# A change to a kernel

A Trainium2 kernel in Tile. Each change is traced through the code before it is run; then its result is given, and at the end why.

## The inputs

From the reference program:

~~~python
kernel_name = 'mk_pixart_resid_d2_seqx_r8_7837e1'
~~~

The reference program's inputs, by name, type and shape:

~~~text
x: float32 [16, 128, 128]
cond_1024: float32 [16, 128]
ctx_1024: float32 [16, 77, 128]
L0_xcond_attn1_wq: float32 [128, 1024]
L0_xcond_attn1_wk: float32 [128, 1024]
L0_xcond_attn1_wv: float32 [128, 1024]
L0_xcond_attn1_wo: float32 [1024, 128]
L0_xcond_attn1_bo: float32 [128]
L0_xcond_attn2_wq: float32 [128, 1024]
L0_xcond_attn2_wk: float32 [128, 1024]
L0_xcond_attn2_wv: float32 [128, 1024]
L0_xcond_attn2_wo: float32 [1024, 128]
L0_xcond_attn2_bo: float32 [128]
L0_xcond_ff_w1: float32 [128, 1024]
L0_xcond_ff_b1: float32 [1024]
L0_xcond_ff_w2: float32 [512, 128]
L0_xcond_ff_b2: float32 [128]
L0_xcond_norm1_w: float32 [128, 256]
L0_xcond_norm1_b: float32 [256]
L0_xcond_norm2_w: float32 [128, 256]
L0_xcond_norm2_b: float32 [256]
L0_xcond_norm3_w: float32 [128, 256]
L0_xcond_norm3_b: float32 [256]
L0_ffn_sg: float32 [352, 128]
L0_ffn_su: float32 [352, 128]
L0_ffn_sd: float32 [128, 352]
L0_ffn_rg: float32 [7, 352, 128]
L0_ffn_ru: float32 [7, 352, 128]
L0_ffn_rd: float32 [7, 128, 352]
L0_ffn_wr: float32 [7, 128]
L0_ffn_rb: float32 [7]
L1_xcond_q_mu: float32 [1, 1, 128]
L1_xcond_q_logsig: float32 [1, 1, 128]
L1_xcond_lnkv_g: float32 [128]
L1_xcond_lnkv_b: float32 [128]
L1_xcond_lnq_g: float32 [128]
L1_xcond_lnq_b: float32 [128]
L1_xcond_lnm_g: float32 [128]
L1_xcond_lnm_b: float32 [128]
L1_xcond_lnp_g: float32 [128]
L1_xcond_lnp_b: float32 [128]
L1_xcond_wk: float32 [128, 128]
L1_xcond_bk: float32 [128]
L1_xcond_wv: float32 [128, 128]
L1_xcond_bv: float32 [128]
L1_xcond_wq: float32 [128, 128]
L1_xcond_bq: float32 [128]
L1_xcond_wu: float32 [128, 128]
L1_xcond_bu: float32 [128]
L1_xcond_w1: float32 [128, 128]
L1_xcond_b1: float32 [128]
L1_xcond_w2: float32 [128, 128]
L1_xcond_b2: float32 [128]
L1_ffn_w_gate: float32 [128, 8]
L1_ffn_b_gate: float32 [8]
L1_ffn_W1: float32 [8, 128, 512]
L1_ffn_b1: float32 [8, 512]
L1_ffn_W2: float32 [8, 512, 128]
L1_ffn_b2: float32 [8, 128]
~~~

## The kernel

This version passes the check below.

~~~python
import math
from contextlib import ExitStack
import concourse.bass as bass
import concourse.tile as tile
from concourse import mybir
from concourse._compat import with_exitstack
from concourse.ap import dram_disjoint_views
from concourse.masks import make_identity
F32 = mybir.dt.float32
I32 = mybir.dt.int32
AF = mybir.ActivationFunctionType
ALU = mybir.AluOpType
AX = mybir.AxisListType
PSUM = bass.MemoryType.PSUM
P = 128
B = 16
D = 128
NC = 77
H = 16
DH = 64
EX0 = 8
I0 = 352
EX1 = 8
M1 = 512
T_SLOTS = 3
LN_EPS = 1e-5
PARTS = ((0, 12), (12, 4))
WBUFS = 5
WT = 1156
IP = 384
def n_tiles(pairs, ne):
    return (pairs + ne * (P - 1)) // P
C_NORM = 0
C_FFB1 = 6
C_LNKV, C_LNQ, C_LNM = 14, 16, 18
C_BK, C_BV, C_BQ, C_B1S = 20, 21, 22, 23
N_COLS = 24
(R_BO1, R_BO2, R_FFB2, R_QMU, R_QLS, R_LNPG, R_LNPB, R_BU, R_B2S) = range(9)
R_COND = 9
R_SMALL = 25
N_ROWS = 25 * 128 + 23
@with_exitstack
def pixart_kernel(
    ctx: ExitStack,
    tc: tile.TileContext,
    x: bass.AP,
    ctx_tok: bass.AP,
    ctx_feat: bass.AP,
    cond_t: bass.AP,
    cols: bass.AP,
    rows: bass.AP,
    norm_w: bass.AP,
    attn_w: bass.AP,
    glu_w: bass.AP,
    moe0_w: bass.AP,
    slot_w: bass.AP,
    moe1_w: bass.AP,
    gate_w: bass.AP,
    out: bass.AP,
):
    nc = tc.nc
    V, S, G, PE = nc.vector, nc.scalar, nc.gpsimd, nc.tensor
    const = ctx.enter_context(tc.tile_pool(name="const", bufs=1))
    sm = ctx.enter_context(tc.tile_pool(name="sm", bufs=6))
    zp = ctx.enter_context(tc.tile_pool(name="zp", bufs=2))
    att_ctx = ExitStack()
    r = const.tile([P, B, D], F32, name="r")
    cols_sb = const.tile([P, N_COLS], F32, name="cols_sb")
    condT = const.tile([P, B], F32, name="condT")
    brow = const.tile([P, 9, D], F32, name="brow")
    srow = const.tile([P, 23], F32, name="srow")
    gluw = const.tile([P, 12, D], F32, name="gluw")
    slotw = const.tile([P, 6, D], F32, name="slotw")
    gatew = const.tile([P, 15], F32, name="gatew")
    wsh = const.tile([P, 3 * IP], F32, name="wsh")
    ccond = const.tile([B, D], F32, name="ccond")
    xr = x.rearrange("b s d -> s b d")
    dma = nc.sync.dma_start
    class Attention:
        def __init__(self, nm, es, groups, ebufs):
            self.nm, self.groups, self.ebufs = nm, groups, ebufs
            self.sb = es.enter_context(tc.tile_pool(name=f"att{nm}", bufs=2, reuse_waits="tile"))
            cross = [gi for ph, gi in groups if ph == 1]
            self.c0, n = cross[0] * GB, len(cross) * GB
            self.ctxT = self.sb.tile([P, n * NC], F32, name=f"ctxT{nm}", bufs=1)
            self.ksize = max(P if ph == 0 else NC for ph, gi in groups)
            self.w = {}
        def load_ctx(self):
            dma(out=self.ctxT, in_=ctx_feat[:, self.c0 * NC :][:, : self.ctxT.shape[1]])
        def load_w(self, k):
            self.w[k] = self.sb.tile([P, 2048], F32, name=f"wa{self.nm}_{k}", bufs=1)
            dma(out=self.w[k], in_=attn_w[k])
    GB = 2
    GT = GB * P
    NA = PARTS[0][1] // GB
    att = Attention("a", att_ctx, [(0, gi) for gi in range(B // GB)] + [(1, gi) for gi in range(NA)], 4)
    x0 = att.sb.tile([P, B, D], F32, name="x0", bufs=1)
    def load_x(b, n):
        dma(out=x0[:, b : b + n, :], in_=xr[:, b : b + n, :])
    normw = att.sb.tile([P, 6, D], F32, name="normw", bufs=1)
    load_x(0, 2)
    dma(out=cols_sb, in_=cols)
    dma(out=condT, in_=cond_t)
    dma(out=normw, in_=norm_w.rearrange("p (k d) -> p k d", d=D))
    att.load_w(0)
    att.load_w(1)
    dma(out=brow, in_=rows[0, 0 : 9 * D].partition_broadcast(P).rearrange("p (k d) -> p k d", d=D))
    dma(out=srow, in_=rows[0, R_SMALL * D : N_ROWS].partition_broadcast(P))
    for b in range(2, B, 2):
        load_x(b, 2)
    att.load_ctx()
    att.load_w(2)
    att.load_w(3)
    dma(out=gluw, in_=glu_w.rearrange("p (k d) -> p k d", d=D))
    dma(out=gatew, in_=gate_w)
    dma(out=wsh, in_=moe0_w[0:P, :])
    dma(out=slotw, in_=slot_w.rearrange("p (k d) -> p k d", d=D))
    dma(out=ccond, in_=rows[0, R_COND * D : (R_COND + B) * D].rearrange("(b d) -> b d", d=D))
    att.psS = att_ctx.enter_context(tc.tile_pool(name="psS", bufs=2, space=PSUM))
    att.psT = att_ctx.enter_context(tc.tile_pool(name="psT", bufs=2, space=PSUM))
    att.psM = att_ctx.enter_context(tc.tile_pool(name="psM", bufs=2, space=PSUM))
    dram = ctx.enter_context(tc.tile_pool(name="dram", bufs=1, space=bass.MemoryType.DRAM))
    zero_sb = zp.tile([P, 4, D], F32, name="zero_sb", tag="z")
    G.memset(zero_sb, 0.0)
    def scratch(nm, nt):
        z = dram.tile([nt * P, D], F32, name=f"sorted_z{nm}")
        y = dram.tile([nt * P, D], F32, name=f"sorted_y{nm}")
        for j in range(0, nt, 4):
            n = min(4, nt - j)
            dma(out=z[j * P : (j + n) * P, :].rearrange("(k p) d -> p k d", p=P), in_=zero_sb[:, :n, :])
        return z, y
    ident = const.tile([P, P], F32, name="ident")
    make_identity(nc, ident)
    def col(i, p=P):
        return cols_sb[:p, i : i + 1]
    ada_sc = const.tile([P, 3, B], F32, name="ada_sc")
    ada_sh = const.tile([P, 3, B], F32, name="ada_sh")
    for k in range(3):
        pe = att.psM.tile([P, 2, B], F32, name=f"ada{k}", tag="mm")
        for j in range(2):
            PE.matmul(pe[:, j, :], lhsT=normw[:, 2 * k + j, :], rhs=condT, start=True, stop=True)
        V.tensor_scalar(ada_sc[:, k, :], pe[:, 0, :], col(C_NORM + 2 * k), 1.0, ALU.add, ALU.add)
        V.tensor_scalar(ada_sh[:, k, :], pe[:, 1, :], col(C_NORM + 2 * k + 1), None, ALU.add)
    mhalf = const.tile([P, 4], F32, name="mhalf")
    G.memset(mhalf, -0.5)
    def small(nm, tag, p, n, lane):
        return sm.tile([P, 4], F32, name=f"{tag}{nm}", tag=f"{tag}{lane}", bufs=2 if type(lane) is int else 6)[:p, :n]
    def rsqrt(v, p, n, nm, lane):
        y = small(nm, "y", p, n, lane)
        G.tensor_tensor(y, v, mhalf[:p, :n], ALU.pow)
        return y
    def ln_stats(src, p, n, nm, lane=""):
        st = sm.tile([P, 4, 6], F32, name=f"st{nm}", tag=f"st{lane}", bufs=2 if type(lane) is int else 6)[:p, :n, :]
        for i in range(n):
            V.bn_stats(st[:, i, :], src[:, i, :])
        me, qe, mo, qo = (st[:, :, k] for k in (1, 2, 4, 5))
        dm, mean, q = (small(nm, k, p, n, lane) for k in ("dm", "mv", "qq"))
        if type(lane) is int:
            G.tensor_tensor(mean, me, mo, ALU.add)
            G.tensor_scalar(mean, mean, -0.5, None, ALU.mult)
        V.tensor_tensor(dm, me, mo, ALU.subtract)
        V.scalar_tensor_tensor(q, qe, D * LN_EPS, qo, ALU.add, ALU.add)
        V.scalar_tensor_tensor(dm, dm, 0.25, dm, ALU.mult, ALU.mult)
        V.scalar_tensor_tensor(q, q, 1.0 / D, dm, ALU.mult, ALU.add)
        rs = rsqrt(q, p, n, nm, lane)
        if type(lane) is int:
            G.tensor_tensor(mean, mean, rs, ALU.mult)
            return rs, mean
        V.tensor_tensor(mean, me, mo, ALU.add)
        V.tensor_scalar(mean, mean, 0.5, None, ALU.mult)
        return rs, mean
    def normalize(dst, src, rs, mean, n):
        for i in range(n):
            V.tensor_scalar(
                dst[:, i, :], src[:, i, :], mean[:, i : i + 1], rs[:, i : i + 1], ALU.subtract, ALU.mult
            )
    def scale_shift(dst, src, rs, nmr, n):
        for i in range(n):
            V.tensor_scalar(dst[:, i, :], src[:, i, :], rs[:, i : i + 1], nmr[:, i : i + 1], ALU.mult, ALU.add)
    def normalize_on(dst, src, rs, nmr, n, k):
        scale_shift(dst, src, rs, nmr, k)
        for i in range(k, n):
            S.activation(dst[:, i, :], src[:, i, :], AF.Identity, bias=nmr[:, i : i + 1], scale=rs[:, i : i + 1])
    def transpose_n(z, p, n, t):
        for i in range(n):
            PE.transpose(t[:, i, :p], z[:, i, :], ident[:p, :p])
        return t
    def row_add(ap, k, n):
        G.tensor_tensor(ap, ap, brow[:, k, :].unsqueeze(1).to_broadcast([P, n, D]), ALU.add)
    def attn_query_key(A, ph, gi):
        b0 = gi * GB
        nm = f"{A.nm}{ph}_{gi}"
        rg = r[:, b0 : b0 + GB, :]
        z = zp.tile([P, 4, D], F32, name=f"za{nm}", tag="z")[:, :GB, :]
        if ph == 0:
            xg = x0[:, b0 : b0 + GB, :]
            rs, mean = ln_stats(xg, P, GB, f"i{nm}", A.lane)
            normalize(rg, xg, rs, mean, GB)
        rs, mean = ln_stats(rg, P, GB, f"j{nm}", A.lane)
        normalize(z, rg, rs, mean, GB)
        row_add(rg, R_BO1 if ph == 0 else R_BO2, GB)
        t = transpose_n(z, P, GB, A.bank("t", [P, 4, P], f"ta{nm}"))
        hT = zp.tile([P, 512], F32, name=f"ha{nm}", tag="h")[:, :GT]
        for i in range(GB):
            b = b0 + i
            S.activation(
                hT[:, i * P : (i + 1) * P], t[:, i, :], AF.Identity,
                bias=ada_sh[:, ph, b : b + 1], scale=ada_sc[:, ph, b : b + 1],
            )
        nk = P if ph == 0 else NC
        kvT = hT if ph == 0 else A.ctxT[:, (b0 - A.c0) * NC : (b0 - A.c0 + GB) * NC]
        wqk, wvo = A.w[2 * ph], A.w[2 * ph + 1]
        qT = A.sb.tile([P, 8, GT], F32, name=f"q{nm}", tag="q")
        kT = A.sb.tile([P, 8, GB * A.ksize], F32, name=f"k{nm}", tag="k")
        for dst, src, w0, n in ((qT, hT, 0, GT), (kT, kvT, 1024, GB * nk)):
            for c in range(0, 8, 2):
                pq = A.bank("mm", [P, 2, 256], f"pq{nm}_{w0}_{c}")
                for j in range(2):
                    w = w0 + (c + j) * P
                    PE.matmul(pq[:, j, :n], lhsT=wqk[:, w : w + P], rhs=src, start=True, stop=True)
                S.copy(dst[:, c : c + 2, :n], pq[:, :, :n])
        return dict(b0=b0, nk=nk, qT=qT, kT=kT, kvT=kvT, w=wvo, nm=nm)
    def attn_value(A, st, i):
        nk, nm = st["nk"], f"{st['nm']}_{i}"
        st["v", i] = v = A.sb.tile([P, H, DH], F32, name=f"v{nm}", tag="v", bufs=4)
        for hh in range(2):
            pv = A.bank("mm", [P, 8, DH], f"pv{nm}_{hh}")
            PE.matmul(
                pv[:nk].rearrange("p h d -> p (h d)"), lhsT=st["kvT"][:, i * nk : (i + 1) * nk],
                rhs=st["w"][:, hh * 512 : (hh + 1) * 512], start=True, stop=True,
            )
            S.copy(v[:nk, hh * 8 : (hh + 1) * 8, :], pv[:nk])
    def scores(A, st, i, hg):
        nk, nm = st["nk"], f"{st['nm']}_{i}_{hg}"
        pairs = A.scores(nm)
        for j in range(4):
            for par in range(2):
                h0, c = par * DH, 4 * hg + j
                PE.matmul(
                    pairs[par // (2 // len(pairs))][:, par % (2 // len(pairs)), j * nk : (j + 1) * nk],
                    lhsT=st["qT"][h0 : h0 + DH, c, i * P : (i + 1) * P],
                    rhs=st["kT"][h0 : h0 + DH, c, i * nk : (i + 1) * nk],
                    start=True, stop=True,
                )
        n = 2 // len(pairs)
        out = []
        for k, ps in enumerate(pairs):
            pv = ps[:, :, : 4 * nk].rearrange("p a (j k) -> p a j k", k=nk)
            mx = sm.tile([P, 2, 4], F32, name=f"mx{nm}_{k}", tag=f"mx{A.lane}")[:, :n]
            V.tensor_reduce(mx, pv, AX.X, ALU.max)
            e = A.sb.tile([P, n, 4, A.ksize], F32, name=f"e{nm}_{k}", tag="e", bufs=A.ebufs)[:, :, :, :nk]
            V.tensor_tensor(e, pv, mx.unsqueeze(3).to_broadcast([P, n, 4, nk]), ALU.subtract)
            S.activation(e, e, AF.Exp, scale=1.0 / math.sqrt(DH))
            ri = sm.tile([P, 2, 4], F32, name=f"ri{nm}_{k}", tag=f"ri{A.lane}")[:, :n]
            V.tensor_reduce(ri, e, AX.X, ALU.add)
            V.reciprocal(ri, ri)
            G.tensor_tensor(e, e, ri.unsqueeze(3).to_broadcast([P, n, 4, nk]), ALU.mult)
            out += [e[:, a] for a in range(n)]
        return out
    def attend_t(A, st, i, hg, e):
        nk, nm = st["nk"], f"{st['nm']}_{i}_{hg}"
        out = []
        for par in range(2):
            t = A.bank("t", [P, 4, P], f"te{nm}_{par}")
            for j in range(4):
                PE.transpose(t[:nk, j, :], e[par][:, j, :], ident)
            eT = A.sb.tile([P, 4, P], F32, name=f"eT{nm}_{par}", tag="eT", bufs=4)
            (S.copy if par == 0 else V.tensor_copy)(eT[:nk], t[:nk])
            out.append(eT)
        return out
    def attend_v(A, st, i, hg, eT, oT):
        nk = st["nk"]
        po = A.bank("mm", [P, 4, P], f"po{st['nm']}_{i}_{hg}")
        for j in range(4):
            for par in range(2):
                PE.matmul(
                    po[par * DH : (par + 1) * DH, j, :], lhsT=st["v", i][:nk, 8 * hg + 2 * j + par, :],
                    rhs=eT[par][:nk, j, :], start=True, stop=True,
                )
        (S.copy if hg == 0 else V.tensor_copy)(oT[:, 4 * hg : 4 * hg + 4, :], po)
    def attn_project(A, st, i, oT):
        b = st["b0"] + i
        y = A.bank("mm", [P, D], f"ya{st['nm']}_{i}")
        for c in range(8):
            PE.matmul(
                y, lhsT=oT[:, c, :], rhs=st["w"][:, 1024 + c * D : 1024 + (c + 1) * D],
                start=(c == 0), stop=(c == 7),
            )
        V.tensor_tensor(r[:, b, :], y, r[:, b, :], ALU.add)
    def attentions(A):
        groups = A.groups
        units = [(n, i) for n in range(len(groups)) for i in range(GB)]
        states = {}
        def prepare(n):
            if n < len(groups):
                states[n] = attn_query_key(A, *groups[n])
                for i in range(GB):
                    attn_value(A, states[n], i)
        prepare(0)
        e_next = [scores(A, states[0], 0, hg) for hg in range(2)]
        late = None
        for n, (g, i) in enumerate(units):
            st, e = states[g], e_next
            if i == 0:
                prepare(g + 1)
            if n + 1 < len(units):
                g1, i1 = units[n + 1]
                e_next = [scores(A, states[g1], i1, hg) for hg in range(2)]
            oT = A.sb.tile([P, 8, P], F32, name=f"oT{A.nm}{g}_{i}", tag="oT")
            eT = [attend_t(A, st, i, hg, e[hg]) for hg in range(2)]
            if late:
                attn_project(A, *late)
            for hg in range(2):
                attend_v(A, st, i, hg, eT[hg], oT)
            late = (st, i, oT)
            if n + 1 == len(units):
                attn_project(A, *late)
            yield
    def glu_prologue(g):
        rg = r[:, 4 * g : 4 * g + 4, :]
        rs, mean = ln_stats(rg, P, 4, f"gl{g}", "")
        z = zp.tile([P, 4, D], F32, name=f"zgl{g}", tag="z")
        normalize(z, rg, rs, mean, 4)
        xg = zp.tile([P, 4, D], F32, name=f"xg{g}", tag="x")
        dma(out=xg, in_=xr[:, 4 * g : 4 * g + 4, :])
        t = transpose_n(z, P, 4, lane(g, [P, 4, P], f"tgl{g}"))
        hT = zp.tile([P, 512], F32, name=f"hg{g}", tag="h")
        for i in range(4):
            b = 4 * g + i
            V.tensor_scalar(
                hT[:, i * P : (i + 1) * P], t[:, i, :], ada_sc[:, 2, b : b + 1], ada_sh[:, 2, b : b + 1],
                ALU.mult, ALU.add,
            )
        row_add(rg, R_FFB2, 4)
        G.tensor_tensor(rg, rg, xg, ALU.add)
        return hT
    def token_major(y, lhs, rhs, n):
        for t in range(4):
            for c in range(n):
                PE.matmul(
                    y[:, t, :], lhsT=lhs(c)[:, t * P : (t + 1) * P], rhs=rhs(c),
                    start=(c == 0), stop=(c == n - 1),
                )
    att.lane = ""
    att.bank = lambda tag, shape, nm: (att.psT if tag == "t" else att.psM).tile(shape, F32, name=nm, tag=tag)
    att.scores = lambda nm: [att.psS.tile([P, 2, 512], F32, name=f"s{nm}", tag="s")]
    for _ in attentions(att):
        pass
    att_ctx.close()
    pools = {}
    stage = ExitStack()
    def psum(es, nm, bufs):
        pools[nm] = es.enter_context(tc.tile_pool(name=f"ps{nm}{len(pools)}", bufs=bufs, space=PSUM, reuse_waits="tile"))
    psum(ctx, "x", 1)
    psum(stage, "wide", 2)
    psum(stage, "lane", 2)
    psum(stage, "b", 3)
    def lane(g, shape, nm):
        if "b" in pools:
            return pools["lane" if g < 3 else "b"].tile(shape, F32, name=nm, tag="t")
        return pools["lane"].tile(shape, F32, name=nm, tag=f"mm{g}")
    def wide(nm):
        return pools["wide"].tile([P, 512], F32, name=nm, tag="s")
    def result(shape, nm):
        return pools["x"].tile(shape, F32, name=nm, tag="x")
    ph = ctx.enter_context(tc.tile_pool(name="ph", bufs=2, reuse_waits="tile"))
    wt = ctx.enter_context(tc.tile_pool(name="wt", bufs=WBUFS, reuse_waits="tile"))
    rt = ctx.enter_context(tc.tile_pool(name="rt", bufs=1, reuse_waits="tile"))
    def glu_body(g, hT, bank, result):
        u = [ph.tile([P, 512], F32, name=f"u{g}_{c}", tag="act", bufs=5) for c in range(4)]
        for c in range(4):
            ps = {}
            for j in (1, 0):
                ps[j] = bank([P, 512], f"glu{g}_{c}_{j}")
                PE.matmul(ps[j], lhsT=gluw[:, 4 * j + c, :], rhs=hT, start=True, stop=True)
            ge = ph.tile([P, 512], F32, name=f"ge{g}_{c}", tag="gate")
            S.activation(ge, ps[1], AF.Gelu, bias=col(C_FFB1 + 4 + c))
            V.scalar_tensor_tensor(u[c], ps[0], col(C_FFB1 + c), ge, ALU.add, ALU.mult)
        y = result([P, 4, D], f"yg{g}")
        token_major(y, lambda c: u[c], lambda c: gluw[:, 8 + c, :], 4)
        rg = r[:, 4 * g : 4 * g + 4, :]
        V.tensor_tensor(rg, y, rg, ALU.add)
    def one_hot_max(lg, ne, nm, oh, lane):
        m = small(nm, "m", P, 4, lane)
        V.tensor_reduce(m, lg, AX.X, ALU.max)
        V.tensor_tensor(oh, lg, m.unsqueeze(2).to_broadcast([P, 4, ne]), ALU.is_equal)
        desc = srow[:, 23 - ne : 23].unsqueeze(1).to_broadcast([P, 4, ne])
        V.tensor_tensor(oh, oh, desc, ALU.mult)
        f = small(nm, "f", P, 4, lane)
        V.tensor_reduce(f, oh, AX.X, ALU.max)
        V.tensor_tensor(oh, oh, f.unsqueeze(2).to_broadcast([P, 4, ne]), ALU.is_equal)
        return m
    def router(i, zT, w0, ne, bias0, nm):
        pl = lane(i, [P, 4, 8], f"pl{nm}")
        for t in range(4):
            PE.matmul(pl[:, t, :ne], lhsT=zT[:, t * P : (t + 1) * P], rhs=gatew[:, w0 : w0 + ne], start=True, stop=True)
        lg = sm.tile([P, 4, 8], F32, name=f"lg{nm}", tag=f"lg{i}", bufs=1)[:, :, :ne]
        V.tensor_tensor(lg, pl[:, :, :ne], srow[:, bias0 : bias0 + ne].unsqueeze(1).to_broadcast([P, 4, ne]), ALU.add)
        return lg
    slots = rt.tile([P, B, D], F32, name="slots")
    before = rt.tile([P, P], F32, name="before")
    G.memset(before, 1.0)
    G.affine_select(
        out=before, in_=before, compare_op=ALU.is_gt, fill=0.0, base=0, pattern=[[1, P]], channel_multiplier=-1
    )
    ones = rt.tile([P, P], F32, name="ones")
    G.memset(ones, 1.0)
    NTM = n_tiles(2 * PARTS[0][1] * P, EX0 - 1)
    tile0 = rt.tile([P, NTM], F32, name="tile0")
    G.iota(tile0, pattern=[[P, NTM]], base=0, channel_multiplier=0, allow_small_or_imprecise_dtypes=True)
    w_issue = []
    class Routed:
        def __init__(self, kind, part, ne, nk, w, w0):
            self.nm = nm = f"{kind}{part}_"
            self.ws, self.then = [], None
            self.part, self.ne, self.nk, self.w, self.w0 = part, ne, nk, w, w0
            self.b0, self.nb = PARTS[part]
            nb = self.nb
            self.nt = n_tiles(nk * nb * P, ne)
            self.sz, self.sy = scratch(nm, self.nt)
            self.z = slots[:, self.b0 : self.b0 + nb, :]
            self.oh = self.tile([P, nk, nb, ne], "oh")
            self.any = self.tile([P, nb + 1, ne], "any")
            self.cum = self.tile([P, nb + 1, ne], "cum")
            self.wk = self.tile([P, nk, nb], "wk")
            V.memset(self.any[:, nb, :], 0.0)
            V.memset(self.cum[:, 0, :], 0.0)
        def tile(self, shape, tag, dt=F32):
            return rt.tile(shape, dt, name=f"{tag}{self.nm}", tag=f"{tag}{self.part}")
        def group(self, i):
            return slice(4 * i, 4 * i + 4)
        def normed(self, i, nm):
            g = self.b0 // 4 + i
            rg = r[:, 4 * g : 4 * g + 4, :]
            rs, mean = ln_stats(rg, P, 4, nm, g)
            z = self.z[:, self.group(i), :]
            scale_shift(z, rg, rs, mean, 4)
            t = transpose_n(z, P, 4, lane(g, [P, 4, P], f"t{nm}"))
            zT = rt.tile([P, 512], F32, name=f"zT{nm}", tag="zT", bufs=3)
            S.copy(zT, t.rearrange("p a b -> p (a b)"))
            return zT
        def count(self, i):
            for b in range(4 * i, 4 * i + 4):
                V.tensor_tensor(self.cum[:, b + 1, :], self.cum[:, b, :], self.any[:, b, :], ALU.add)
        def sort(self):
            nm, ne, nk, nt, nb = self.nm, self.ne, self.nk, self.nt, self.nb
            pr = lane(self.b0 // 4, [P, nb + 1, ne], f"rank{nm}")
            PE.matmul(pr, lhsT=before, rhs=self.any, start=True, stop=False)
            PE.matmul(pr, lhsT=ones, rhs=self.cum, start=False, stop=True)
            ci = rt.tile([P, ne], I32, name=f"ci{nm}", tag="ci")
            V.tensor_scalar(ci, pr[:, nb, :], float(P - 1), None, ALU.add)
            V.tensor_scalar(ci, ci, 7, 7, ALU.logical_shift_right, ALU.logical_shift_left)
            sc = [rt.tile([P, 16], F32, name=f"sc{nm}{k}", tag=f"sc{k}") for k in range(4)]
            for t in sc:
                V.memset(t[:, :8], 0.0)
            V.tensor_copy(sc[0][:, 8 : 8 + ne], ci)
            for k in range(3):
                V.tensor_tensor(
                    sc[k + 1][:, 8 : 8 + ne], sc[k][:, 8 : 8 + ne], sc[k][:, 8 - (1 << k) : 8 + ne - (1 << k)], ALU.add
                )
            ends, starts = sc[3][:, 8 : 8 + ne], sc[3][:, 7 : 7 + ne]
            past = rt.tile([P, NTM, 8], F32, name=f"past{nm}", tag="past")[:1, :nt, :ne]
            V.tensor_tensor(
                past, tile0[:1, :nt].unsqueeze(2).to_broadcast([1, nt, ne]),
                ends[:1].unsqueeze(1).to_broadcast([1, nt, ne]), ALU.is_ge,
            )
            te = rt.tile([1, NTM], F32, name=f"te{nm}", tag="te")[:, :nt]
            V.tensor_reduce(te, past, AX.X, ALU.add)
            self.row = self.tile([1, nt], "row", I32)
            V.tensor_scalar(te, te, float(ne - 1), float(P), ALU.min, ALU.mult)
            V.tensor_scalar(self.row, te, float(self.w0), None, ALU.add)
            at = rt.tile([P, nb, ne], F32, name=f"at{nm}", tag="at")
            V.tensor_tensor(at, pr[:, :nb, :], starts.unsqueeze(1).to_broadcast([P, nb, ne]), ALU.add)
            V.tensor_tensor(self.oh, self.oh, at.unsqueeze(1).to_broadcast([P, nk, nb, ne]), ALU.mult)
            sl = rt.tile([P, nk, nb], F32, name=f"sl{nm}", tag="sl")
            V.tensor_reduce(sl, self.oh, AX.X, ALU.add)
            self.slot = self.tile([P, nk * nb], "slot", I32)
            V.tensor_copy(self.slot, sl.rearrange("p k b -> p (k b)"))
        def weights(self):
            j = len(self.ws)
            if j == self.nt:
                if self.then:
                    self.then.weights()
                return
            w = wt.tile([P, WT], F32, name=f"w{self.nm}{j}", tag="w")
            with tc.issue_after(w_issue[-1]) if w_issue else ExitStack():
                row = nc.sync.value_load(
                    self.row[0:1, j : j + 1], min_val=self.w0, max_val=self.w0 + (self.ne - 1) * P
                )
                w_issue.append(dma(out=w[:, : self.w.shape[1]], in_=self.w[bass.ds(row, P), :]).ins)
            self.ws.append(w)
        def scatter(self):
            nb = self.nb
            views = dram_disjoint_views(self.sz, self.nk * nb)
            for n in range(self.nk * nb):
                G.indirect_dma_start(
                    out=views[n], out_offset=bass.IndirectOffsetOnAxis(ap=self.slot[:, n : n + 1], axis=0),
                    in_=self.z[:, n % nb, :], in_offset=None,
                )
        def tiles(self, up, down):
            nt, zs, zT, acts = self.nt, {}, {}, {}
            while len(self.ws) < min(WBUFS - 1, nt):
                self.weights()
            def turn(j, t):
                if j % 4 == 0:
                    n = min(4, nt - j)
                    zs[0] = rt.tile([P, 4, D], F32, name=f"zs{self.nm}{j}", tag="zs", bufs=2)
                    dma(
                        out=zs[0][:, :n, :],
                        in_=self.sz[j * P : (j + n) * P, :].rearrange("(k p) d -> p k d", p=P),
                    )
                PE.transpose(t, zs[0][:, j % 4, :], ident)
                zT[j] = ph.tile([P, P], F32, name=f"zTn{self.nm}{j}", tag="zTn", bufs=3)
                S.copy(zT[j], t)
            def finish(j):
                y = pools["x"].tile([P, D], F32, name=f"yn{self.nm}{j}", tag="x")
                ys = ph.tile([P, D], F32, name=f"ys{self.nm}{j}", tag="ysn", bufs=4)
                down(self.ws[j], acts[j], y, ys)
                self.weights()
                nc.scalar.dma_start(out=self.sy[j * P : (j + 1) * P, :], in_=ys)
            turn(0, pools["x"].tile([P, P], F32, name=f"tn{self.nm}", tag="x"))
            for j in range(nt + 1):
                steps = up(self.ws[j], zT[j], f"{self.nm}{j}") if j < nt else None
                if steps:
                    spare = next(steps)
                if j + 1 < nt:
                    turn(j + 1, spare)
                if steps:
                    acts[j] = next(steps)
                if j >= 1:
                    finish(j - 1)
        def combine(self, i):
            for b in range(4 * i, 4 * i + 4):
                for k in range(self.nk):
                    yb = ph.tile([P, D], F32, name=f"yg{self.nm}{b}_{k}", tag="ygn", bufs=4)
                    n = k * self.nb + b
                    G.indirect_dma_start(
                        out=yb, out_offset=None, in_=self.sy,
                        in_offset=bass.IndirectOffsetOnAxis(ap=self.slot[:, n : n + 1], axis=0),
                    )
                    rb = r[:, self.b0 + b, :]
                    V.scalar_tensor_tensor(rb, yb, self.wk[:, k, b : b + 1], rb, ALU.mult, ALU.add)
    def moe0_route(R, i):
        nm, gs, g = f"{R.nm}{i}", R.group(i), R.b0 // 4 + i
        zT = R.normed(i, nm)
        ne = EX0 - 1
        lg = router(g, zT, 0, ne, 0, nm)
        m1 = one_hot_max(lg, ne, f"a{nm}", R.oh[:, 0, gs, :], g)
        oh1, oh2 = R.oh[:, 0, gs, :], R.oh[:, 1, gs, :]
        lg2 = sm.tile([P, 4, 8], F32, name=f"lg2{nm}", tag=f"lg2{g}", bufs=1)[:, :, :ne]
        V.scalar_tensor_tensor(lg2, oh1, -3e38, lg, ALU.mult, ALU.add)
        m2 = one_hot_max(lg2, ne, f"b{nm}", oh2, g)
        V.tensor_tensor(R.any[:, gs, :], oh1, oh2, ALU.add)
        R.count(i)
        th = small(nm, "th", P, 4, g)
        V.tensor_tensor(th, m1, m2, ALU.subtract)
        S.activation(th, th, AF.Tanh, scale=0.5)
        V.tensor_scalar(R.wk[:, 0, gs], th, 0.5, 0.5, ALU.mult, ALU.add)
        V.tensor_scalar(R.wk[:, 1, gs], th, -0.5, 0.5, ALU.mult, ALU.add)
        return zT
    def silu_gate(a, gate, up, nm, n):
        th = ph.tile([P, 512], F32, name=f"th{nm}", tag="gate")[:, :n]
        S.activation(th, gate, AF.Tanh, scale=0.5)
        gs = ph.tile([P, 512], F32, name=f"gs{nm}", tag="gate2")[:, :n]
        V.scalar_tensor_tensor(gs, th, 1.0, gate, ALU.add, ALU.mult)
        V.scalar_tensor_tensor(a, gs, 0.5, up, ALU.mult, ALU.mult)
    def moe0_shared(R, i, zT):
        g = R.b0 // 4 + i
        a = [ph.tile([P, 512], F32, name=f"ma{g}_{c}", tag="act", bufs=5) for c in range(3)]
        for c in range(3):
            ps = [wide(f"gu{g}_{c}_{j}") for j in range(2)]
            for j in range(2):
                w = j * IP + c * P
                PE.matmul(ps[j], lhsT=wsh[:, w : w + P], rhs=zT, start=True, stop=True)
            silu_gate(a[c], ps[0], ps[1], f"s{g}_{c}", 512)
        y = pools["x"].tile([P, 4, D], F32, name=f"ym{g}", tag="x")
        token_major(y, lambda c: a[c], lambda c: wsh[:, 2 * IP + c * D : 2 * IP + (c + 1) * D], 3)
        rg = r[:, 4 * g : 4 * g + 4, :]
        V.tensor_tensor(rg, y, rg, ALU.add)
    def moe0_up(w, zT, nm):
        ps = []
        for j in range(2):
            ps.append(wide(f"gu{nm}_{j}"))
            for c in range(3):
                k = j * IP + c * P
                PE.matmul(ps[j][:, c * P : (c + 1) * P], lhsT=w[:, k : k + P], rhs=zT, start=True, stop=True)
            if j == 0:
                yield ps[0][:, IP:]
        a = ph.tile([P, IP], F32, name=f"a{nm}", tag="acts", bufs=4)
        silu_gate(a, ps[0][:, :IP], ps[1][:, :IP], nm, IP)
        yield a
    def moe0_down(w, a, y, ys):
        for c in range(3):
            PE.matmul(
                y, lhsT=a[:, c * P : (c + 1) * P], rhs=w[:, 2 * IP + c * D : 2 * IP + (c + 1) * D],
                start=(c == 0), stop=(c == 2),
            )
        S.copy(ys, y)
    W_K, W_V, W_Q, W_U, W_1, W_2 = range(6)
    SC = math.sqrt(D)
    def work(g, nm, shape=(P, 512)):
        return slp.tile(list(shape), F32, name=nm, tag=f"w{g}", bufs=2)
    def slot_context(g):
        b0, n = 4 * g, 4 * NC
        cg = slp.tile([NC, 4, D], F32, name=f"ctx{g}", tag="ctx")
        with tc.issue_after(w_issue[-1]):
            dma(out=cg, in_=ctx_tok.rearrange("b n d -> n b d")[:, b0 : b0 + 4, :])
        rs, mean = ln_stats(cg, NC, 4, f"c{g}", g)
        z = work(g, f"zc{g}", [P, 4, D])[:NC]
        scale_shift(z, cg, rs, mean, 4)
        t = transpose_n(z, NC, 4, lane(g, [P, 4, P], f"tc{g}"))
        xT = work(g, f"hc{g}")[:, :n]
        V.tensor_scalar(
            xT.rearrange("p (b n) -> p b n", n=NC), t[:, :, :NC], col(C_LNKV), col(C_LNKV + 1), ALU.mult, ALU.add
        )
        pk = lane(g, [P, 512], f"pk{g}")
        PE.matmul(pk[:, :n], lhsT=slotw[:, W_K, :], rhs=xT, start=True, stop=True)
        V.tensor_scalar(skT[:, b0 * NC : b0 * NC + n], pk[:, :n], col(C_BK), -SC, ALU.add, ALU.mult)
        pv = lane(g, [P, 512], f"pvs{g}")
        PE.matmul(pv[:, :n], lhsT=slotw[:, W_V, :], rhs=xT, start=True, stop=True)
        vT = work(g, f"vT{g}")[:, :n]
        V.tensor_scalar(vT, pv[:, :n], col(C_BV), None, ALU.add)
        pu = lane(g, [P, 4, D], f"pu{g}")
        for i in range(4):
            PE.matmul(pu[:NC, i, :], lhsT=vT[:, i * NC : (i + 1) * NC], rhs=slotw[:, W_U, :], start=True, stop=True)
        V.tensor_tensor(
            vu[:, b0 : b0 + 4, 0:D], pu[:NC], brow[:NC, R_BU, :].unsqueeze(1).to_broadcast([NC, 4, D]), ALU.add
        )
    def slot_prologue():
        G.memset(vu[:, :, D : D + 1], 1.0)
        G.tensor_tensor(ccond, ccond, brow[:B, R_B2S, :], ALU.add)
        S.activation(eqs, brow[:, R_QLS, :], AF.Exp)
        for g in range(4):
            slot_context(g)
    def slot_init(g):
        sl, rg = slots[:, 4 * g : 4 * g + 4, :], r[:, 4 * g : 4 * g + 4, :]
        rs, mean = ln_stats(rg, P, 4, f"n{g}", g)
        scale_shift(sl, rg, rs, mean, 4)
        V.tensor_tensor(sl, sl, eqs.unsqueeze(1).to_broadcast([P, 4, D]), ALU.mult)
        row_add(sl, R_QMU, 4)
    def slot_norm_t(g, nm, c):
        sl = slots[:, 4 * g : 4 * g + 4, :]
        rs, mean = ln_stats(sl, P, 4, nm, g)
        z = work(g, f"z{nm}", [P, 4, D])
        normalize_on(z, sl, rs, mean, 4, 2)
        t = transpose_n(z, P, 4, lane(g, [P, 4, P], f"t{nm}"))
        hT = work(g, f"h{nm}")
        S.activation(hT, t.rearrange("p a b -> p (a b)"), AF.Identity, bias=col(c + 1), scale=col(c))
        return hT
    def slot_query(it, g):
        nm = f"q{it}_{g}"
        hT = slot_norm_t(g, nm, C_LNQ)
        pq = lane(g, [P, 512], f"p{nm}")
        PE.matmul(pq, lhsT=slotw[:, W_Q, :], rhs=hT, start=True, stop=True)
        qT = work(g, f"qs{nm}")
        S.activation(qT, pq, AF.Identity, bias=col(C_BQ))
        return qT
    def slot_attend(it, g, qT):
        nm, b0 = f"{it}_{g}", 4 * g
        pl = lane(g, [P, 4, P], f"pls{nm}")[:NC]
        for i in range(4):
            b = b0 + i
            PE.matmul(
                pl[:, i, :], lhsT=skT[:, b * NC : (b + 1) * NC], rhs=qT[:, i * P : (i + 1) * P], start=True, stop=True
            )
        mx = small(nm, "smx", NC, 4, g)
        V.tensor_reduce(mx, pl, AX.X, ALU.min)
        e = work(g, f"se{nm}", [P, 4, P])[:NC]
        ri = small(nm, "sri", NC, 4, g)
        for i in range(4):
            S.activation(e[:, i, :], pl[:, i, :], AF.Exp, bias=mx[:, i : i + 1], scale=-1.0, accum_out=ri[:, i : i + 1])
        V.reciprocal(ri, ri)
        for i in range(4):
            G.tensor_scalar(e[:, i, :], e[:, i, :], ri[:, i : i + 1], 1e-8, ALU.mult, ALU.add)
        return e
    def slot_update(it, g, e):
        nm, b0 = f"{it}_{g}", 4 * g
        for h in range(2):
            pu = lane(g, [P, 2, D + 1], f"su{nm}_{h}")
            for i in range(2):
                k = 2 * h + i
                PE.matmul(pu[:, i, :], lhsT=e[:, k, :], rhs=vu[:, b0 + k, :], start=True, stop=True)
            ri = small(f"{nm}_{h}", "sru", P, 2, g)
            V.reciprocal(ri, pu[:, :, D])
            for i in range(2):
                sl = slots[:, b0 + 2 * h + i, :]
                V.scalar_tensor_tensor(sl, pu[:, i, 0:D], ri[:, i : i + 1], sl, ALU.mult, ALU.add)
    def slot_mlp_in(it, g):
        return slot_norm_t(g, f"m{it}_{g}", C_LNM)
    def slot_mlp(it, g, hT):
        nm = f"{it}_{g}"
        sl = slots[:, 4 * g : 4 * g + 4, :]
        p1 = lane(g, [P, 512], f"p1{nm}")
        PE.matmul(p1, lhsT=slotw[:, W_1, :], rhs=hT, start=True, stop=True)
        ge = work(g, f"sge{nm}")
        S.activation(ge, p1, AF.Gelu, bias=col(C_B1S))
        y = lane(g, [P, 4, D], f"ys{nm}")
        PE.matmul(y.rearrange("p a d -> p (a d)"), lhsT=ident, rhs=sl.rearrange("p a d -> p (a d)"), start=True, stop=False)
        for t in range(4):
            b = 4 * g + t
            PE.matmul(y[:, t, :], lhsT=ident[:B, b : b + 1].to_broadcast([B, P]), rhs=ccond, start=False, stop=False)
            PE.matmul(
                y[:, t, :], lhsT=ge[:, t * P : (t + 1) * P], rhs=slotw[:, W_2, :], start=False, stop=(t == 3)
            )
        return y
    def slot_close(it, g, y):
        sl = slots[:, 4 * g : 4 * g + 4, :]
        rs, mean = ln_stats(y, P, 4, f"p{it}_{g}", g)
        normalize_on(sl, y, rs, mean, 4, 0)
        for k, op in ((R_LNPG, ALU.mult), (R_LNPB, ALU.add)):
            V.tensor_tensor(sl, sl, brow[:, k, :].unsqueeze(1).to_broadcast([P, 4, D]), op)
    def moe1_route(R, i):
        nm, gs, g = f"{R.nm}{i}", R.group(i), R.b0 // 4 + i
        zT = R.normed(i, nm)
        lg = router(g, zT, 7, EX1, 7, nm)
        m = one_hot_max(lg, EX1, nm, R.oh[:, 0, gs, :], g)
        V.tensor_copy(R.any[:, gs, :], R.oh[:, 0, gs, :])
        R.count(i)
        ex = sm.tile([P, 4, 8], F32, name=f"ex{nm}", tag=f"lg2{g}", bufs=1)
        V.tensor_tensor(ex, lg, m.unsqueeze(2).to_broadcast([P, 4, EX1]), ALU.subtract)
        S.activation(ex, ex, AF.Exp)
        pm = R.wk[:, 0, gs]
        V.tensor_reduce(pm, ex, AX.X, ALU.add)
        V.reciprocal(pm, pm)
    def moe1_up(w, zT, nm):
        acts = []
        for j in range(2):
            ps = wide(f"h1{nm}_{j}")
            spare = ps[:, 3 * P :]
            for c in range(2):
                k = (2 * j + c) * P
                PE.matmul(ps[:, c * P : (c + 1) * P], lhsT=w[:, k : k + P], rhs=zT, start=True, stop=True)
            a = ph.tile([P, 2, P], F32, name=f"a{nm}_{j}", tag="acts", bufs=4)
            for c in range(2):
                src, b1 = ps[:, c * P : (c + 1) * P], 2 * M1 + 2 * j + c
                if j == 0:
                    S.activation(a[:, c, :], src, AF.Relu, bias=w[:, b1 : b1 + 1])
                else:
                    V.tensor_scalar(a[:, c, :], src, w[:, b1 : b1 + 1], 0.0, ALU.add, ALU.max)
                acts.append(a[:, c, :])
            if j == 0:
                yield spare
        yield acts
    def moe1_down(w, a, y, ys):
        for c in range(4):
            PE.matmul(y, lhsT=a[c], rhs=w[:, M1 + c * D : M1 + (c + 1) * D], start=(c == 0), stop=(c == 3))
        V.tensor_tensor(ys, y, w[:, 2 * M1 + 4 : 2 * M1 + 4 + D], ALU.add)
    outr = out.rearrange("b s d -> s b d")
    def slot_turn(it, gs):
        qs = {g: slot_query(it, g) for g in gs}
        es = {g: slot_attend(it, g, qs[g]) for g in gs}
        hs = {}
        for g in gs:
            slot_update(it, g, es[g])
            hs[g] = slot_mlp_in(it, g)
        ys = {g: slot_mlp(it, g, hs[g]) for g in gs}
        for g in gs:
            slot_close(it, g, ys[g])
            if it == T_SLOTS - 1:
                rg = r[:, 4 * g : 4 * g + 4, :]
                V.tensor_tensor(rg, rg, slots[:, 4 * g : 4 * g + 4, :], ALU.add)
    def route(R, rt_):
        return [rt_(R, i) for i in range(R.nb // 4)]
    def sort(R):
        R.sort()
        R.scatter()
    m0 = [Routed("m", p, EX0 - 1, 2, moe0_w, P) for p in range(2)]
    glu_h = [glu_prologue(0)]
    for g in range(3):
        if g < 2:
            glu_h.append(glu_prologue(g + 1))
        glu_body(g, glu_h[g], lambda shape, nm: wide(nm), result)
    zA = route(m0[0], moe0_route)
    sort(m0[0])
    for _ in range(WBUFS - 1):
        m0[0].weights()
    for i in range(3):
        moe0_shared(m0[0], i, zA[i])
    with ExitStack() as es:
        att = Attention("b", es, [(1, gi) for gi in range(NA, B // GB)], 8)
        att.lane = "b"
        att.bank = lambda tag, shape, nm: lane(3, shape, nm)
        att.scores = lambda nm: [lane(3, [P, 1, 512], f"s{nm}_{par}") for par in range(2)]
        att.load_ctx()
        for k in (2, 3):
            att.load_w(k)
        for _ in attentions(att):
            pass
    glu_body(3, glu_prologue(3), *[lambda shape, nm: lane(3, shape, nm)] * 2)
    zB = route(m0[1], moe0_route)
    sort(m0[1])
    m0[0].then = m0[1]
    stage.close()
    del pools["b"]
    psum(ctx, "wide", 3)
    psum(ctx, "lane", 1)
    slp = ctx.enter_context(tc.tile_pool(name="slp", bufs=1, reuse_waits="tile"))
    skT = slp.tile([P, B * NC], F32, name="skT")
    vu = slp.tile([NC, B, D + 1], F32, name="vu")
    eqs = slp.tile([P, D], F32, name="eqs")
    m0[0].tiles(moe0_up, moe0_down)
    moe0_shared(m0[1], 0, zB[0])
    m0[1].tiles(moe0_up, moe0_down)
    slot_prologue()
    for i in range(3):
        m0[0].combine(i)
        slot_init(i)
    m0[1].combine(0)
    slot_init(3)
    for it in range(T_SLOTS):
        slot_turn(it, range(4))
    m1 = [Routed("n", p, EX1, 1, moe1_w, 0) for p in range(2)]
    for p in range(2):
        route(m1[p], moe1_route)
        sort(m1[p])
        m1[p].tiles(moe1_up, moe1_down)
    for p in range(2):
        for i in range(PARTS[p][1] // 4):
            m1[p].combine(i)
            b0 = PARTS[p][0] + 4 * i
            dma(out=outr[:, b0 : b0 + 4, :], in_=r[:, b0 : b0 + 4, :])
def _layout(a):
    import numpy as np
    cat = np.concatenate
    def chunks(w):
        return cat(np.split(w, w.shape[0] // P, axis=0), axis=1)
    def column(*vs):
        return cat([v.reshape(-1, P).T for v in vs], axis=1)
    l0, l1 = "L0_xcond_", "L1_xcond_"
    cols = column(
        *[a[f"{l0}norm{k}_b"] for k in (1, 2, 3)], a[l0 + "ff_b1"],
        *[a[l1 + n] for n in ("lnkv_g", "lnkv_b", "lnq_g", "lnq_b", "lnm_g", "lnm_b", "bk", "bv", "bq", "b1")],
    )
    rows = cat(
        [a[l0 + n].ravel() for n in ("attn1_bo", "attn2_bo", "ff_b2")]
        + [a[l1 + n].ravel() for n in ("q_mu", "q_logsig", "lnp_g", "lnp_b", "bu", "b2")]
        + [a["cond_1024"].ravel(), a["L0_ffn_rb"], a["L1_ffn_b_gate"], np.arange(8, 0, -1, dtype=np.float32)]
    )[None]
    attn = []
    for k in ("attn1_", "attn2_"):
        attn.append(cat([a[l0 + k + "wq"], a[l0 + k + "wk"]], axis=1))
        attn.append(cat([a[l0 + k + "wv"], chunks(a[l0 + k + "wo"])], axis=1))
    f = "L0_ffn_"
    gs = [a[f + "sg"], *a[f + "rg"]]
    us = [a[f + "su"], *a[f + "ru"]]
    ds = [a[f + "sd"], *a[f + "rd"]]
    def wide(w):
        return cat([w, np.zeros((w.shape[0], IP - I0), np.float32)], axis=1)
    moe0 = [cat([wide(g.T), wide(u.T), chunks(wide(d).T)], axis=1) for g, u, d in zip(gs, us, ds)]
    moe1 = [
        cat([w1, chunks(w2), b1.reshape(-1, P).T, np.broadcast_to(b2, (P, D))], axis=1)
        for w1, w2, b1, b2 in zip(*[a["L1_ffn_" + n] for n in ("W1", "W2", "b1", "b2")])
    ]
    return {
        "x": a["x"],
        "ctx_tok": a["ctx_1024"],
        "ctx_feat": a["ctx_1024"].reshape(B * NC, D).T,
        "cond_t": a["cond_1024"].T,
        "cols": cols,
        "rows": rows,
        "norm_w": cat([a[f"{l0}norm{k}_w"] for k in (1, 2, 3)], axis=1),
        "attn_w": np.stack(attn),
        "glu_w": cat([a[l0 + "ff_w1"], chunks(a[l0 + "ff_w2"])], axis=1),
        "moe0_w": cat(moe0, axis=0),
        "slot_w": cat([a[l1 + n] for n in ("wk", "wv", "wq", "wu", "w1", "w2")], axis=1),
        "moe1_w": cat(moe1, axis=0),
        "gate_w": cat([a[f + "wr"].T, a["L1_ffn_w_gate"]], axis=1),
    }
def kernel(**inputs):
    import numpy as _np
    import concourse.bacc as _bacc
    import concourse.tile as _tile
    from concourse import mybir as _mybir
    from concourse.bass_utils import run_bass_kernel_spmd as _run
    nc = _bacc.Bacc("TRN2", target_bir_lowering=False, num_devices=1)
    arrays, args = {}, []
    for name, v in _layout({k: _np.asarray(v) for k, v in inputs.items()}).items():
        v = _np.ascontiguousarray(v)
        arrays[f"in_{name}_dram"] = v
        args.append(nc.dram_tensor(f"in_{name}_dram", v.shape, _mybir.dt.from_np(v.dtype), kind="ExternalInput").ap())
    args.append(nc.dram_tensor("out_0_dram", (B, P, D), _mybir.dt.float32, kind="ExternalOutput").ap())
    with _tile.TileContext(nc) as tc:
        pixart_kernel(tc, *args)
    r = _run(nc, [arrays], core_ids=[0])
    return r.results[0]["out_0_dram"]
~~~

## The check

Each version is built for the chip and then run in the instruction-level simulator with its race detector on. The run must end, and the outputs must be finite and agree with the reference within bounds. A version can fail by a data race, a semaphore race, a deadlock, NaN or inf, wrong values, a read of memory that it has not written, or a refusal by the build. The simulator fills memory that was never written with NaN and refuses most reads of bytes that still belong to an earlier tile. Tile gives a tile its slot at its first write; tiles of one tag take their slots in the order in which the code first writes them, while other ready work may be reordered; a deadlock over slots is found when the kernel is built.

## Change 1, to the kernel above

~~~diff
--- before.py
+++ after.py
@@ -222,7 +222,7 @@
         return dict(b0=b0, nk=nk, qT=qT, kT=kT, kvT=kvT, w=wvo, nm=nm)
     def attn_value(A, st, i):
         nk, nm = st["nk"], f"{st['nm']}_{i}"
-        st["v", i] = v = A.sb.tile([P, H, DH], F32, name=f"v{nm}", tag="v", bufs=4)
+        st["v", i] = v = A.sb.tile([P, H, DH], F32, name=f"v{nm}", tag="v", bufs=A.vbufs)
         for hh in range(2):
             pv = A.bank("mm", [P, 8, DH], f"pv{nm}_{hh}")
             PE.matmul(
@@ -341,7 +341,7 @@
                     y[:, t, :], lhsT=lhs(c)[:, t * P : (t + 1) * P], rhs=rhs(c),
                     start=(c == 0), stop=(c == n - 1),
                 )
-    att.lane = ""
+    att.lane, att.vbufs = "", 4
     att.bank = lambda tag, shape, nm: (att.psT if tag == "t" else att.psM).tile(shape, F32, name=nm, tag=tag)
     att.scores = lambda nm: [att.psS.tile([P, 2, 512], F32, name=f"s{nm}", tag="s")]
     for _ in attentions(att):
@@ -367,7 +367,7 @@
     wt = ctx.enter_context(tc.tile_pool(name="wt", bufs=WBUFS, reuse_waits="tile"))
     rt = ctx.enter_context(tc.tile_pool(name="rt", bufs=1, reuse_waits="tile"))
     def glu_body(g, hT, bank, result):
-        u = [ph.tile([P, 512], F32, name=f"u{g}_{c}", tag="act", bufs=5) for c in range(4)]
+        u = [ph.tile([P, 512], F32, name=f"u{g}_{c}", tag="act", bufs=4) for c in range(4)]
         for c in range(4):
             ps = {}
             for j in (1, 0):
@@ -559,14 +559,14 @@
         V.tensor_scalar(R.wk[:, 1, gs], th, -0.5, 0.5, ALU.mult, ALU.add)
         return zT
     def silu_gate(a, gate, up, nm, n):
-        th = ph.tile([P, 512], F32, name=f"th{nm}", tag="gate")[:, :n]
+        th = ph.tile([P, n], F32, name=f"th{nm}", tag=f"th{n}")
         S.activation(th, gate, AF.Tanh, scale=0.5)
-        gs = ph.tile([P, 512], F32, name=f"gs{nm}", tag="gate2")[:, :n]
+        gs = ph.tile([P, n], F32, name=f"gs{nm}", tag=f"gs{n}")
         V.scalar_tensor_tensor(gs, th, 1.0, gate, ALU.add, ALU.mult)
         V.scalar_tensor_tensor(a, gs, 0.5, up, ALU.mult, ALU.mult)
     def moe0_shared(R, i, zT):
         g = R.b0 // 4 + i
-        a = [ph.tile([P, 512], F32, name=f"ma{g}_{c}", tag="act", bufs=5) for c in range(3)]
+        a = [ph.tile([P, 512], F32, name=f"ma{g}_{c}", tag="act", bufs=4) for c in range(3)]
         for c in range(3):
             ps = [wide(f"gu{g}_{c}_{j}") for j in range(2)]
             for j in range(2):
@@ -778,7 +778,7 @@
         moe0_shared(m0[0], i, zA[i])
     with ExitStack() as es:
         att = Attention("b", es, [(1, gi) for gi in range(NA, B // GB)], 8)
-        att.lane = "b"
+        att.lane, att.vbufs = "b", 2
         att.bank = lambda tag, shape, nm: lane(3, shape, nm)
         att.scores = lambda nm: [lane(3, [P, 1, 512], f"s{nm}_{par}") for par in range(2)]
         att.load_ctx()
~~~

### Trace

1. The diff, hunk by hunk.
 - `attn_value`: the depth of tag "v" becomes `A.vbufs`.
 - `att.lane, att.vbufs = "", 4`: attention "a" keeps depth 4.
 - `glu_body`: `u` tiles in tag "act" go from depth 5 to 4.
 - `silu_gate`: `th` and `gs` leave tags "gate" and "gate2" for `th{n}` and `gs{n}`, with shape [P, n] and the pool's default depth 2.
 - `moe0_shared`: tag "act" goes from 5 to 4, matching `glu_body`.
 - `att.lane, att.vbufs = "b", 2`: attention "b" gets depth 2 for "v".

2. Names. Is `A.vbufs` set before it is read? `attn_value` runs only inside `attentions`. Both objects receive `vbufs` on the `att.lane` line, before their `for _ in attentions(att)`. The name is defined in both cases.

3. Space in `ph`, bytes per partition.
 - "act" loses 2048 and "gate2" loses 2 × 2048 = 4096.
 - "gate" stays for `ge`.
 - Added: th512 and gs512 at 4096 each, th384 and gs384 at 3072 each, in all 14336. Net change is +8192.
 - Attention "b" loses two v tiles of 16 × 64 × 4 = 4096, so −8192.
 - While pool "attb" is open the sum is therefore the same as before, byte for byte.
 - After it closes, `slp` holds skT 4928, vu 8256, eqs 512, ctx 2048 and work 8 × 2048 = 16384, about 32 KB. Pool "attb" held about 78 KB: w 16384, q 16384, k 9856, v 8192, e 9856, eT 8192, oT 8192, ctxT 1232. The later phase therefore stays well below that peak.
 - Pool "atta" closes before `ph` opens. There is no space refusal.

4. Tag "act" at depth 4. Does one body need more than four at once? `glu_body` has u[0..3], all read by `token_major`. Body g+1's first `u` write needs a slot that body g's `token_major` frees. That needs only `y` from `result` (pool "x", depth 1), which the previous `V.tensor_tensor(rg, y, rg, ALU.add)` frees. The wide banks held by g+1's `ps` tiles are not needed by `token_major` of g. `moe0_shared` uses three. For `glu_body(3)`, `u3_0` waits on `ma2_*` readers, whose `y` is in pool "x" while `glu_body(3)` uses lane "b". No cycle appears here.

5. `silu_gate`. For n = 512 (shared) `th` is written by Tanh and read by the next V op; `gs` is written and read next. For n = 384 (routed) the pattern is the same. Each shape has its own tag, and each tile is fully written before it is read: gate `ps[0][:, :IP]` is 384 wide, matching [P, 384]. The operands are legal as before. This closes.

6. Tag "v" in attention "a". `prepare(g+1)` allocates two new v tiles while the two of g are alive: four live, depth 4. Unchanged.

7. Tag "v" in attention "b". `NA = 12 // 2 = 6`, so groups are (1,6) and (1,7): two groups, four units.
 - `prepare(0)` writes v for (0,0) and (0,1), filling both slots.
 - Scores for unit 0 follow, with `e` at depth 8.
 - Unit n=0, (g,i) = (0,0): `if i == 0: prepare(g + 1)` runs `prepare(1)`, and `n < len(groups)` holds as 1 < 2.
 - `attn_value(A, states[1], 0)` first writes v(1,0) through `S.copy(v[:nk, ...], pv[:nk])`. Its slot is that of v(0,0).
 - The last reader of v(0,0) is `attend_v(A, st, 0, hg, ...)` of unit 0, which comes later in the code, after `prepare(1)`, scores of unit 1 and `attend_t`.

8. Can the builder simply hoist `attend_v` of unit 0 ahead of that blocked copy? Ready work may be reordered, so the v tag alone does not settle it. The PSUM tiles that `attend_v` needs have to be checked.
 - `att.bank = lambda tag, shape, nm: lane(3, shape, nm)`, and `lane` with "b" in pools and g = 3 returns `pools["b"].tile(..., tag="t")`.
 - `psum(stage, "b", 3)`: three slots, one tag, whatever `tag` argument `bank` was given. `att.scores` also draws from it.

9. First writes in tag "t" of pool "b", in code order from `prepare(1)`:
 - four `pq` tiles for q and four for k, each freed by its `S.copy`. q and k have default depth 2, so group 1's slots are free.
 - pv(1,0) hh=0, pv(1,0) hh=1, pv(1,1) hh=0, pv(1,1) hh=1.
 - four score tiles of unit 1, `te` tiles of unit 0 (2 × 2), then `po` of unit 0.
 
 pv(1,0) hh=0 takes a slot and its matmul runs. Its only reader is the copy into v(1,0), which waits for v(0,0). pv(1,0) hh=1 takes the second slot and waits likewise. pv(1,1) hh=0 takes the third, waiting for v(0,1). pv(1,1) hh=1 has no slot.

10. Does anything else release one of the three? Each is released only after its copy to v. v(0,0) is released only after `attend_v` of unit 0, which writes `po` from the same tag, behind pv(1,1) hh=1, the score tiles and the `te` tiles. Tiles of one tag are first written in code order, so `te` and `po` of unit 0 cannot go ahead. `attend_t` cannot start either, since its `te` tile is in the same queue. The cycle is: copy v(1,0) → release of v(0,0) → `po` of unit 0 → slot in "t" → copy v(1,0). Even an arrangement with more PSUM slots free at the start ends the same way, since four pv tiles exceed three slots.

11. Could this be a stale read instead? Slot reuse is guarded by the release of v(0,0), so v(1,0) never overwrites it early. It does not surface as wrong values. The remaining places closed in steps 3 to 5.

12. Weighing: one fault, the circular wait between the two v slots and the three slots of pool "b". It depends on no particular schedule, because both orders in the cycle are fixed. The forecast is a deadlock over slots, found when the kernel is built, at `prepare(1)` of attention "b".

Verdict before the run: it deadlocks (chance of passing: 3 in 100).

### Result

The version deadlocked.

~~~text
DeadlockException: Deadlock detected!
Tile anyn1__9142 (needed by I-9145, InstMemset from kernel.py::426) is waiting for a slot of tag 'any1' of pool 'rt' (bufs=1); all of that tag's slots are held by anym1__3996.
Tile cumn1__9143 (needed by I-9146, InstMemset from kernel.py::427) is waiting for a slot of tag 'cum1' of pool 'rt' (bufs=1); all of that tag's slots are held by cumm1__3997.
Tile scn0_0_9309 (needed by I-9313, InstMemset from kernel.py::455) is waiting for a slot of tag 'sc0' of pool 'rt' (bufs=1); all of that tag's slots are held by scm1_0_5485.
Tile scn0_1_9310 (needed by I-9314, InstMemset from kernel.py::455) is waiting for a slot of tag 'sc1' of pool 'rt' (bufs=1); all of that tag's slots are held by scm1_1_5486.
Tile scn0_2_9311 (needed by I-9315, InstMemset from kernel.py::455) is waiting for a slot of tag 'sc2' of pool 'rt' (bufs=1); all of that tag's slots are held by scm1_2_5487.
Tile scn0_3_9312 (needed by I-9316, InstMemset from kernel.py::455) is waiting for a slot of tag 'sc3' of pool 'rt' (bufs=1); all of that tag's slots are held by scm1_3_5488.
Tile vb1_7_0_4914 (needed by I-4917, InstTensorCopy from kernel.py::232) is waiting for a slot of tag 'v' of pool 'attb' (bufs=2); all of that tag's slots are held by vb1_6_0_4786, vb1_6_1_4793.
Tile pvb1_7_1_1_4925 (needed by I-4926, InstMatmult from kernel.py::228) is waiting for a slot of tag 't' of pool 'psb3' (bufs=3); all of that tag's slots are held by pvb1_7_0_0_4915, pvb1_7_0_1_4918, pvb1_7_1_0_4922.
If the tiles on a line above must be live at the same time, raise bufs= for their tag or give some of them another tag.
  line 882, in kernel: with _tile.TileContext(nc) as tc:
~~~

## Trying a fix

Steps 7 to 10 found this fault. The `v` line is `vb1_7_0_4914` waiting on `vb1_6_0_4786` and `vb1_6_1_4793`; the `t` line is `pvb1_7_1_1_4925` behind three `pvb1_7` tiles in pool `psb3`. Values must be written per unit, since deeper `v` costs space.

~~~diff
--- before.py
+++ after.py
@@ -295,6 +295,4 @@
             if n < len(groups):
                 states[n] = attn_query_key(A, *groups[n])
-                for i in range(GB):
-                    attn_value(A, states[n], i)
         prepare(0)
         e_next = [scores(A, states[0], 0, hg) for hg in range(2)]
@@ -302,4 +300,5 @@
         for n, (g, i) in enumerate(units):
             st, e = states[g], e_next
+            attn_value(A, st, i)
             if i == 0:
                 prepare(g + 1)
~~~

Each unit now writes its own v, so at depth 2 its slot waits on `attend_v` two units back, earlier in the code. In attention "a", `kvT` is `hT`, which now lives longer: groups g and g+1 fill the two "h" slots, and g+2 comes after the last value of g. Space is unchanged; restoring depth 4 would add 8192 bytes beside about 212400 of roughly 212992. The residual risk is a fault the deadlock hid. Chance of passing: 90 in 100.

The patched version passed the check.

The passing run confirms that writing v per unit removes the circular wait; the patched version was not run on a chip. The patch cures the fault and keeps every line of the change. It gives up the early v writes in attention "a" too, where depth 4 did not need this. "must be written per unit" is too strong: writing the next group's v after `attend_v` would also do. "`kvT` is `hT`" holds only for `ph == 0`.

## Why change 1 failed

Tile's slot rule decides the case: tiles of one tag are first written in code order, and a slot is free only after its tile's last reader, so no wait may lead to work queued behind it. Before the change, depth 4 for "v" held two groups at once, so the copies of group 7 waited on no reader and freed their PSUM slots.

On a chip. The build stops while the instructions are being ordered, so no program exists and nothing reaches a chip.

The trace in hindsight. The forecast was right, and steps 7 to 10 decided it. Two details are off, and neither changes the verdict. Step 9's list leaves out the transpose tile `ta` that `attn_query_key` takes through `A.bank("t", ...)` before the `pq` tiles; it is freed by the `S.activation` calls that read it. Step 4 has `u3_0` wait on the readers of `ma2_*`, but those are three tiles in four slots, so only the later `u3` tiles need their slots. The result settles step 8's question, whether hoisting `attend_v` could save the build. It also bears out step 11, since the failure came as a wait over slots. The message does not dispute the space sums of step 3 or the "act" order of step 4, and the patched version passes with those edits kept. The trace named no second fault, and the passing run showed none.

To carry over. When a tag's depth is cut below the number of tiles that the code's order keeps live at once, check whether a later tile's first write stands before the last readers of the tile whose slot it needs, and whether the producers waiting on that write can fill another tag that those readers' own work also needs. Here four `pv` tiles met three slots.
